# Masking of the first low-rank projection: PSUM banks 6 and 7 read one whole bank per Vector instruction, with semaphore counts to match

A Trainium2 kernel in raw Bass, reviewed for correctness before it was run.

## The reference

~~~python
import numpy as np
import jax
import jax.numpy as jnp
def _softmax(x, axis=-1):
    return jax.nn.softmax(x, axis=axis)
def _gelu(x):
    return jax.nn.gelu(x, approximate=True)
def _silu(x):
    return jax.nn.silu(x)
def _sigmoid(x):
    return jax.nn.sigmoid(x)
def _layernorm(x, axis=-1, eps=1e-05):
    m = jnp.mean(x, axis=axis, keepdims=True)
    v = jnp.var(x, axis=axis, keepdims=True)
    return (x - m) / jnp.sqrt(v + eps)
def _scatter_add(tgt, idx, src, axis=0):
    return tgt.at[idx].add(src)
def _segment_sum(src, seg, n):
    return jax.ops.segment_sum(src, seg, n)
kernel_name = 'mk_adaln_ffn_d2_seqx_r8_5cb313'
def setup_inputs(seed: int=0):
    np.random.seed(seed)
    _w = jnp.asarray
    def _rec_inputs():
        import jax
        import jax.numpy as jnp
        _rk = jax.random.key(seed)
        x = 7.22e-05 + 1 * jax.random.normal(jax.random.fold_in(_rk, 1), (8, 128, 512), jnp.float32)
        _lenS = 128 - jax.random.randint(jax.random.fold_in(_rk, 7), (8,), 0, max(1, 128 // 4) + 1, jnp.int32)
        _lenS2 = 128 - jax.random.randint(jax.random.fold_in(_rk, 8), (8,), 0, max(1, 128 // 4) + 1, jnp.int32)
        itok_B_2_6 = jax.random.randint(jax.random.fold_in(_rk, 11), (8,), 2, 7, jnp.int32)
        condB_coeff = 0.00219231 + 0.0100837 * jax.random.normal(jax.random.fold_in(_rk, 12), (8,), jnp.float32)
        _validS = jnp.arange(128)[None, :] < _lenS[:, None]
        _validS2 = jnp.arange(128)[None, :] < _lenS2[:, None]
        _causal = jnp.tril(jnp.ones((128, 128), dtype=bool))
        mask_Bx4096x4096_ik1 = jnp.where(jnp.ones((8, 512, 512), dtype=bool), 1, 0).astype(jnp.int32)
        return (x, itok_B_2_6, condB_coeff, mask_Bx4096x4096_ik1)
    x, itok_B_2_6, condB_coeff, mask_Bx4096x4096_ik1 = _rec_inputs()
    def _L0_cond_setup():
        import jax, jax.numpy as jnp
        import numpy as np
        B, N, H, F = (4, 64, 512, 1376)
        L, R, RANK = (1, 16, 16)
        SCALE = 0.5
        key = jax.random.key(seed)
        ks = jax.random.split(key, 12)
        nrm = lambda k, shape, fan: jax.random.normal(k, shape, jnp.float32) * fan ** (-0.5)
        inp = {'x': jax.random.normal(ks[0], (B, N, H), jnp.float32), 'W_gate': nrm(ks[1], (F, H), H), 'W_up': nrm(ks[2], (F, H), H), 'W_down': nrm(ks[3], (H, F), F), 'A_gate': nrm(ks[4], (L, R, RANK, H), H), 'B_gate': nrm(ks[5], (L, R, F, RANK), RANK), 'A_up': nrm(ks[6], (L, R, RANK, H), H), 'B_up': nrm(ks[7], (L, R, F, RANK), RANK), 'A_down': nrm(ks[8], (L, R, RANK, F), F), 'B_down': nrm(ks[9], (L, R, H, RANK), RANK), 'lora_indices': jax.random.randint(ks[10], (B,), 0, R), 'layer_idx': 0}
        return inp
    _L0_cond_all = _L0_cond_setup()
    _L0_cond_in = {k: v for k, v in _L0_cond_all.items() if k in ('W_gate', 'W_up', 'W_down', 'A_gate', 'B_gate', 'A_up', 'B_up', 'A_down', 'B_down')}
    del _L0_cond_all
    def _L0_ffn_setup():
        import jax, jax.numpy as jnp
        import numpy as np
        B_, S, D_IN, D_OUT = (4, 256, 512, 512)
        N, RANK, ALPHA = (8, 16, 32)
        SCALE = ALPHA / RANK
        key = jax.random.key(seed)
        kx, ka, kb, kw, kbias = jax.random.split(key, 5)
        x = jax.random.normal(kx, (B_, S, D_IN), dtype=jnp.float32)
        lora_A = jax.random.normal(ka, (N, RANK, D_IN), dtype=jnp.float32) * (1.0 / np.sqrt(D_IN))
        lora_B = jax.random.normal(kb, (N, D_OUT, RANK), dtype=jnp.float32) * (1.0 / np.sqrt(RANK))
        W = jax.random.normal(kw, (D_OUT, D_IN), dtype=jnp.float32) * (1.0 / np.sqrt(D_IN))
        bias = jax.random.normal(kbias, (D_OUT,), dtype=jnp.float32) * 0.01
        lora_weights = jnp.full((N,), 1.0 / N, dtype=jnp.float32)
        return {'x': x, 'lora_A': lora_A, 'lora_B': lora_B, 'W': W, 'bias': bias, 'lora_weights': lora_weights}
    _L0_ffn_all = _L0_ffn_setup()
    _L0_ffn_in = {k: v for k, v in _L0_ffn_all.items() if k in ('lora_A', 'lora_B', 'W', 'bias', 'lora_weights')}
    del _L0_ffn_all
    def _L1_cond_setup():
        import jax, jax.numpy as jnp
        import numpy as np
        B, S, D_IN, D_OUT = (4, 64, 512, 512)
        key = jax.random.key(seed)
        k1, k2, k3, k4, k5 = jax.random.split(key, 5)
        hidden_states = jax.random.normal(k1, (B, S, D_IN), dtype=jnp.float32)
        W = jax.random.normal(k2, (D_OUT, D_IN), dtype=jnp.float32) * 0.02
        b = jax.random.normal(k3, (D_OUT,), dtype=jnp.float32) * 0.02
        coeff = jax.random.normal(k4, (B,), dtype=jnp.float32) * 0.01
        mask = jax.random.randint(k5, (B, D_IN, D_OUT), 0, 2, dtype=jnp.int32)
        return {'hidden_states': hidden_states, 'W': W, 'b': b, 'coeff': coeff, 'mask': mask}
    _L1_cond_all = _L1_cond_setup()
    _L1_cond_in = {k: v for k, v in _L1_cond_all.items() if k in ('W', 'b')}
    del _L1_cond_all
    def _L1_ffn_setup():
        import jax, jax.numpy as jnp
        import numpy as np
        BATCH, SEQ, D = (2, 256, 512)
        K, TOPK, RANK = (64, 16, 16)
        ALPHA = 32.0
        SCALING = ALPHA / RANK
        key = jax.random.key(seed)
        k1, k2, k3, k4 = jax.random.split(key, 4)
        x = jax.random.normal(k1, (BATCH, SEQ, D), dtype=jnp.float32)
        A = jax.random.normal(k2, (K, RANK, D), dtype=jnp.float32) * 0.02
        B = jax.random.normal(k3, (K, D, RANK), dtype=jnp.float32) * 0.02
        Wr = jax.random.normal(k4, (K, D), dtype=jnp.float32) * 0.02
        return {'x': x, 'A': A, 'B': B, 'Wr': Wr}
    _L1_ffn_all = _L1_ffn_setup()
    _L1_ffn_in = {k: v for k, v in _L1_ffn_all.items() if k in ('A', 'B', 'Wr')}
    del _L1_ffn_all
    return {'x': x, 'itok_B_2_6': itok_B_2_6, 'condB_coeff': condB_coeff, 'mask_Bx4096x4096_ik1': mask_Bx4096x4096_ik1, 'L0_cond_W_gate': _L0_cond_in['W_gate'], 'L0_cond_W_up': _L0_cond_in['W_up'], 'L0_cond_W_down': _L0_cond_in['W_down'], 'L0_cond_A_gate': _L0_cond_in['A_gate'], 'L0_cond_B_gate': _L0_cond_in['B_gate'], 'L0_cond_A_up': _L0_cond_in['A_up'], 'L0_cond_B_up': _L0_cond_in['B_up'], 'L0_cond_A_down': _L0_cond_in['A_down'], 'L0_cond_B_down': _L0_cond_in['B_down'], 'L0_ffn_lora_A': _L0_ffn_in['lora_A'], 'L0_ffn_lora_B': _L0_ffn_in['lora_B'], 'L0_ffn_W': _L0_ffn_in['W'], 'L0_ffn_bias': _L0_ffn_in['bias'], 'L0_ffn_lora_weights': _L0_ffn_in['lora_weights'], 'L1_cond_W': _L1_cond_in['W'], 'L1_cond_b': _L1_cond_in['b'], 'L1_ffn_A': _L1_ffn_in['A'], 'L1_ffn_B': _L1_ffn_in['B'], 'L1_ffn_Wr': _L1_ffn_in['Wr']}
def reference(x, itok_B_2_6, condB_coeff, mask_Bx4096x4096_ik1, L0_cond_W_gate, L0_cond_W_up, L0_cond_W_down, L0_cond_A_gate, L0_cond_B_gate, L0_cond_A_up, L0_cond_B_up, L0_cond_A_down, L0_cond_B_down, L0_ffn_lora_A, L0_ffn_lora_B, L0_ffn_W, L0_ffn_bias, L0_ffn_lora_weights, L1_cond_W, L1_cond_b, L1_ffn_A, L1_ffn_B, L1_ffn_Wr):
    import jax
    import jax.numpy as jnp
    def _L0_cond_ref(x, W_gate, W_up, W_down, A_gate, B_gate, A_up, B_up, A_down, B_down, lora_indices, layer_idx):
        import jax, jax.numpy as jnp
        import numpy as np
        B, N, H, F = (4, 64, 512, 1376)
        L, R, RANK = (1, 16, 16)
        SCALE = 0.5
        def lora_add(base, inp, A, B):
            Ab = A[layer_idx][lora_indices]
            Bb = B[layer_idx][lora_indices]
            t = jnp.einsum('bri,bni->bnr', Ab, inp)
            return base + jnp.einsum('bor,bnr->bno', Bb, t) * SCALE
        gate = lora_add(jnp.einsum('bnh,fh->bnf', x, W_gate), x, A_gate, B_gate)
        up = lora_add(jnp.einsum('bnh,fh->bnf', x, W_up), x, A_up, B_up)
        act = jax.nn.silu(gate) * up
        down = lora_add(jnp.einsum('bnf,hf->bnh', act, W_down), act, A_down, B_down)
        return down
    def _L0_ffn_ref(x, lora_A, lora_B, W, bias, lora_weights):
        import jax, jax.numpy as jnp
        import numpy as np
        B_, S, D_IN, D_OUT = (4, 256, 512, 512)
        N, RANK, ALPHA = (8, 16, 32)
        SCALE = ALPHA / RANK
        h = jnp.einsum('bsd,nrd->nbsr', x, lora_A)
        coef = (SCALE * lora_weights)[:, None, None]
        lora_out = jnp.einsum('nbsr,nor->bso', h, lora_B * coef)
        base = jnp.einsum('bsd,od->bso', x, W) + bias
        return base + lora_out
    def _L1_cond_ref(hidden_states, W, b, coeff, mask):
        import jax, jax.numpy as jnp
        import numpy as np
        B, S, D_IN, D_OUT = (4, 64, 512, 512)
        output = jnp.einsum('bsi,oi->bso', hidden_states, W) + b
        sign = (2 * mask - 1).astype(hidden_states.dtype)
        diff = jnp.einsum('bsi,bio->bso', hidden_states, sign)
        return output + diff * coeff[:, None, None]
    def _L1_ffn_ref(x, A, B, Wr):
        import jax, jax.numpy as jnp
        import numpy as np
        BATCH, SEQ, D = (2, 256, 512)
        K, TOPK, RANK = (64, 16, 16)
        ALPHA = 32.0
        SCALING = ALPHA / RANK
        prefix = x.shape[:-1]
        xf = x.reshape(-1, x.shape[-1])
        N = xf.shape[0]
        scores = xf @ Wr.T
        top_vals, top_idx = jax.lax.top_k(scores, TOPK)
        gates = jax.nn.softmax(top_vals, axis=-1)
        G = jnp.zeros((N, K), xf.dtype).at[jnp.arange(N)[:, None], top_idx].set(gates)
        h = jnp.einsum('nd,krd->nkr', xf, A)
        out = jnp.einsum('nkr,kdr->nd', h * G[:, :, None], B)
        return (out * SCALING).reshape(*prefix, -1)
    x = x + _L0_ffn_ref(_L0_cond_ref(x, L0_cond_W_gate, L0_cond_W_up, L0_cond_W_down, L0_cond_A_gate, L0_cond_B_gate, L0_cond_A_up, L0_cond_B_up, L0_cond_A_down, L0_cond_B_down, itok_B_2_6, 0), L0_ffn_lora_A, L0_ffn_lora_B, L0_ffn_W, L0_ffn_bias, L0_ffn_lora_weights)
    x = x + _L1_ffn_ref(_L1_cond_ref(x, L1_cond_W, L1_cond_b, condB_coeff, mask_Bx4096x4096_ik1), L1_ffn_A, L1_ffn_B, L1_ffn_Wr)
    return x
_drawn_inputs = setup_inputs
def setup_inputs(seed=0):
    import zlib
    import numpy as np
    out = dict(_drawn_inputs(seed))
    spreads = {'L0_ffn_lora_weights': (0.125, 0.2)}
    factors = {'condB_coeff': 8.0,
     'L0_ffn_bias': 8.0,
     'L1_cond_W': 6.255,
     'L1_cond_b': 8.0,
     'L1_ffn_A': 5.869,
     'L1_ffn_B': 5.862,
     'L1_ffn_Wr': 6.591}
    for name, (base, spread) in spreads.items():
        noise = np.random.default_rng([zlib.crc32(name.encode()), seed]).standard_normal(out[name].shape)
        drawn = base * np.exp(spread * noise) if base else spread * noise
        out[name] = jnp.asarray(drawn.astype(out[name].dtype))
    for name, factor in factors.items():
        out[name] = (out[name] * factor).astype(out[name].dtype)
    return out
~~~

## The kernel before

This version failed with a data race:

~~~text
PsumBankConflict: PSUM bank conflict (core 0): DVE READ(ps) and the earlier PE WRITE(ps) both use PSUM bank 6, partitions 0-31, and nothing orders them: the earlier instruction is PE instruction #98 and engine DVE is only synchronized with PE instructions through #90. Two engines may not access one 2048-byte PSUM bank within the same 32-partition quadrant at the same time, reads included and whether or not their bytes overlap (here partitions 0-127 on PE and 0-127 on DVE): the bank is one single-ported RAM per partition and the hardware does not arbitrate. On trn2 the NEFF runs to completion and NRT reports TRAINIUM_NC_ERROR_TYPE_PSUM_COLLISION (NRT_EXEC_COMPLETED_WITH_ERR, code 1004), a colliding read can return corrupted data and a colliding Activation or DVE write is mostly dropped; measured for every pairing of a PE write, an Activation read or write and a DVE read or write in one block, clean across quadrants and across banks. Order the two with a semaphore wait, or put them on different banks. (neuron-cc's scheduler fences such pairs, in a pass concourse does not run; Tile serializes the accesses to each PSUM bank.)
Prior Instruction I-1921 :  PE Matmult out=[dt.float32@ps_set+3328:[[4096, 128], [1, 256]]] in=[dt.float32r@x_hl_63_set+7424:[[8192, 128], [1, 256]], dt.float32r@a_st_77_set+1664:[[2048, 128], [1, 128]]] start_tensor_calc=False stop_tensor_calc=True tile_size=(128, 128) tile_position=(0, 0)  update:S[t_ready]++1
[cut]
~~~

Parts that the change does not touch are left out, as marked.

~~~python
from contextlib import ExitStack
import numpy as np
import concourse.bass as bass
from concourse import mybir
F32 = mybir.dt.float32
F32R = mybir.dt.float32r
I32 = mybir.dt.int32
ALU = mybir.AluOpType
ACT = mybir.ActivationFunctionType
AX_X = mybir.AxisListType.X
P = 128
BATCH, SEQ, D = 8, 128, 512
T = BATCH * SEQ
KD = D // P
HALF = T // 2
PAIR = 2 * SEQ
NPAIR = BATCH // 2
F = 1376
FT = -(-F // P)
FPAD = FT * P
RANK = 16
ADAPTERS = 16
LORA_SCALE = 0.5
FFN_SCALE = 2.0
MOE_SCALE = 2.0
EXPERTS = 64
TOPK = 16
JT = EXPERTS * RANK // P
PREP = 5
DVE_SPLITS = 4
WC_RAW = 4
W0_AFTER = ((0, 1), (2,), (3,), ())
NEG = -3.0e38
WARM_UP = 10
AD_LOADS_AFTER = 3
AD_SPLITS_AFTER = (5, 6, 7, 8)
KB = 1024
AM_SLOTS = 4
H_ORDER = [(j + dj, s) for j in range(0, JT, AM_SLOTS) for s in range(2) for dj in range(AM_SLOTS)]
HALF_TAIL = len(H_ORDER) - AM_SLOTS
def build(nc, x_t, itok, itok_rows, row_base, coeff, mask_w, w_gu, w_dn, a_gu, a_dn, b_gu, b_dn,
          lora_a, lora_b, lora_w, w0_t, bias0, w1_t, bias1, wr_t, a_moe, b_moe, consts, out):
    with ExitStack() as ctx:
        base = -(-nc.sbuf_base // 32) * 32
        def sem(name):
            return ctx.enter_context(nc.semaphore(name))
        def at(name, shape, dtype, offset):
            return nc.alloc_sbuf_tensor_at(name, shape, dtype, offset=base + offset)
        R_CONST = 0
        R_X = R_CONST + 11 * KB // 4
        R_U = R_X + 32 * KB
        R_T = R_U + 40 * KB
        R_S = R_T + 8 * KB
        R_AD = R_S + 4 * KB
        R_ACT = R_AD + 32 * KB
        assert base + R_ACT + 88 * KB <= nc.sbuf_usable_end
        const_sb = at("const_sb", [P, 448], F32, R_CONST)
        block_mask = const_sb[:, 0:PAIR]
        ident = const_sb[:, PAIR:PAIR + P]
        ident2 = const_sb[:, PAIR + P:PAIR + P + EXPERTS]
        small = R_CONST + 448 * 4
        bias0_sb = at("bias0_sb", [P, KD], F32, small)
# ... lines 63 to 80 left out
        b_st = slots("b_st", [P, NPAIR, 2, P], F32R, 16 * KB)
        t_st = at("t_st", [P, NPAIR, 2, PAIR], F32R, R_T)
        glu = at("glu", [P, 2, HALF], F32, R_S)
        act = at("act", [P, FT * 2 * T], F32R, R_ACT)
# ... lines 85 to 87 left out
        a_st = at("a_st", [P, KD * NPAIR, 2, 2, 32], F32R, st + 20 * KB)
        t_raw = at("t_raw", [P, NPAIR, PAIR], F32, st + 28 * KB)
        warm = at("warm", [P, P + 1], F32, st + 32 * KB)
        ad_st = at("ad_st", [P, FT * NPAIR, 4, 32], F32R, R_AD)
# ... lines 92 to 95 left out
        bd_st = at("bd_st", [P, NPAIR, D], F32R, R_X + 24 * KB)
        td_st = at("td_st", [P, NPAIR, PAIR], F32R, R_T)
        td_raw = at("td_raw", [P, NPAIR, PAIR], F32, R_S)
        d_hl = at("d_hl", [P, 2, KD, T], F32R, R_U)
        la_hl = at("la_hl", [P, 2, D], F32R, R_U + 20 * KB)
# ... lines 101 to 131 left out
        ps = ctx.enter_context(nc.psum_tensor("ps", [P, 8, 512], F32))
# ... lines 133 to 153 left out
        a_hi, a_lo = sem("a_hi"), sem("a_lo")
        t_ready, t_masked, t_hi, t_lo = sem("t_ready"), sem("t_masked"), sem("t_hi"), sem("t_lo")
        gate_ready, up_ready = sem("gate_ready"), sem("up_ready")
        silu_done, glu_done, act_hi, act_lo = sem("silu_done"), sem("glu_done"), sem("act_hi"), sem("act_lo")
# ... lines 158 to 275 left out
        def _(pool):
# ... lines 277 to 281 left out
            pool.wait_ge(dma_rows, 32)
            nc.gpsimd.tensor_scalar(itok_first[:], itok_own[:], RANK, None, ALU.mult).then_inc(row_step, 1)
            pool.wait_ge(row_step, 1)
            nc.gpsimd.tensor_tensor(row_of[:], row_sb[:], itok_first[:].unsqueeze(1).broadcast_to([P, FT, NPAIR]),
                                    ALU.add).then_inc(row_step, 1)
            pool.wait_ge(row_step, 2)
# ... lines 288 to 298 left out
            def split_ad(b):
                own = ad_st[:].rearrange("q (f p) c r -> q f p c r", p=NPAIR)[:, :, b // 2]
                nc.gpsimd.tensor_copy(own[:, :, 0:3, ranks(b)],
                                      ad_raw[:, b].unsqueeze(2).broadcast_to([P, FT, 3, RANK])).then_inc(ad_hi, 1)
                pool.wait_ge(ad_hi, b + 1)
                nc.gpsimd.tensor_tensor(own[:, :, 3, ranks(b)], ad_raw[:, b],
# ... lines 305 to 329 left out
            for b in range(DVE_SPLITS, BATCH):
                pool.wait_ge(wc_hi, b + 1)
                wc, wc_split = wc_raw[b % WC_RAW], wc_hl[b % PREP]
                nc.gpsimd.tensor_tensor(wc_split[:, 1], wc[:], wc_split[:, 0].bitcast(F32),
                                        ALU.subtract).then_inc(wc_lo_late, 1)
            def am_low(j):
                pool.wait_ge(am_hi, j + 1)
                nc.gpsimd.tensor_tensor(am_hl[:, j % AM_SLOTS, 1], am_raw[:, j % 2], am_hl[:, j % AM_SLOTS, 0].bitcast(F32),
                                        ALU.subtract).then_inc(am_lo, 1)
            def bm_low(o):
                pool.wait_ge(bm_hi, o + 1)
                nc.gpsimd.tensor_tensor(bm_hl[:, o % 2, 1], bm_raw[:, o % 2], bm_hl[:, o % 2, 0].bitcast(F32),
                                        ALU.subtract).then_inc(bm_lo, 1)
            for j in range(JT):
                am_low(j)
            for o in range(KD):
                bm_low(o)
        @block.scalar
        def _(act_e):
            def copy(out, in_):
                return nc.scalar.activation(out, in_, ACT.Copy)
            def x_high(k, s):
                if s == 0:
                    act_e.wait_ge(dma_x0[k], 16)
                else:
                    act_e.wait_ge(dma_x1[k], 16)
                half = slice(s * HALF, s * HALF + HALF)
                copy(x_hl[:, 0, k, half], x_raw[:, k, half]).then_inc(x_hi, 1)
            def split_w(f, slot, use):
                act_e.wait_ge(dma_w[slot], 16 * (use - 1))
                if isinstance(f, int) and f == 2:
                    act_e.wait_ge(w0_used, 1)
                else:
                    act_e.wait_ge(up_ready, 2 * f - 2)
                copy(w_hl[slot][:, 0], w_raw[slot][:]).then_inc(w_hi, 1)
            def split_b(f, slot, use):
                act_e.wait_ge(dma_b[slot], 64 * use)
                copy(b_st[slot][:], b_raw[slot][:]).then_inc(b_hi, 1)
            def split(f, slot, use):
                split_w(f, slot, use)
                split_b(f, slot, use)
            def evacuate(f, bank, first=False):
                for s in range(2):
                    act_e.wait_ge(gate_ready, 2 * f + s + 1)
                    if not first:
                        act_e.wait_ge(act_lo, 2 * f + s - 1)
                    nc.scalar.activation(glu[:, s], ps[:, 4 * bank + 2 * s], ACT.Silu).then_inc(silu_done, 1)
                    act_e.wait_ge(glu_done, 2 * f + s + 1)
                    copy(act[:, bass.ds(f * (2 * T) + s * HALF, HALF)], glu[:, s]).then_inc(act_hi, 1)
            for k in range(2):
                act_e.dma_start(w_raw[0][:, k], w_gu[0, :, k]).then_inc(dma_w_chunk[k], 16)
            act_e.wait_ge(warm_set, 1)
            nc.scalar.activation(warm[:, P:P + 1], warm[:, 0:1], ACT.Silu)
            def w_first_high(u, k):
                if u == 0:
                    act_e.wait_ge(dma_w_chunk[k], 16)
                else:
                    act_e.wait_ge(dma_w_second, 16)
                copy(w_hl[u][:, 0, k], w_raw[u][:, k]).then_inc(w_hi, 1)
            for k in range(KD):
                x_high(k, 0)
                w_first_high(0, k)
            for k in range(KD):
                w_first_high(1, k)
            for k in range(KD):
                x_high(k, 1)
            act_e.wait_ge(dma_a, 16 * BATCH)
            for m in range(2):
                for par in range(2):
                    copy(a_part(a_st, m, 0, par), a_own(m, par)).then_inc(a_hi, 1)
            split_b(0, 0, 1)
            split_b(1, 1, 1)
            split_w(2, 0, 2)
            for g in range(2):
                two = slice(2 * g, 2 * g + 2)
                act_e.wait_ge(t_masked, 2 * g + 2)
                copy(t_st[0:64, two, 0], t_raw[0:64, two]).then_inc(t_hi, 1)
                copy(t_st[64:128, two, 1], t_raw[64:128, two]).then_inc(t_hi, 1)
                copy(t_st[64:96, two, 0], t_raw[0:32, two]).then_inc(t_hi, 1)
                copy(t_st[0:32, two, 1], t_raw[64:96, two]).then_inc(t_hi, 1)
            split_b(2, 0, 2)
            evacuate(0, 0, first=True)
            evacuate(1, 1)
            with act_e.Fori(0, (FT - 3) // 2) as i:
                for u in range(2):
                    split(2 * i + 3 + u, 1 - u, i + 2 + u)
                    evacuate(2 * i + 2 + u, u)
            act_e.wait_ge(up_ready, 2 * FT - 2)
            act_e.wait_ge(dma_lora, 32)
            copy(la_hl[:, 0], la_raw[:]).then_inc(lora_hi, 1)
            act_e.wait_ge(lb_scaled, 1)
            copy(lb_hl[:, 0], lb_raw[:]).then_inc(lora_hi, 1)
            evacuate(FT - 1, 0)
            def wd_high(f):
                act_e.wait_ge(dma_wd[f % 2], 16 * (f // 2 + 1))
                if f < 2:
                    act_e.wait_ge(up_ready, 2 * FT)
                else:
                    act_e.wait_ge(down_tiles, f - 1)
                copy(wd_hl[:, f % 2, 0], wd_raw[:, f % 2]).then_inc(wd_hi, 1)
            def form(b):
                act_e.wait_ge(dma_mask[b % WC_RAW], 16 * (b // WC_RAW + 1))
                act_e.wait_ge(coeff_done, 2)
                wc = wc_raw[b % WC_RAW]
                nc.scalar.activation(wc[:], wc[:].bitcast(I32), ACT.Identity, bias=coeff_neg[:, b:b + 1],
                                     scale=coeff2[:, b:b + 1]).then_inc(wc_formed, 1)
            def wc_high(b):
                act_e.wait_ge(wc_added, b + 1)
                if b < 3:
                    act_e.wait_ge(down_tiles, 2 * b + 2)
                elif b == 3:
                    act_e.wait_ge(d_ready, 2 * KD)
                elif b == 4:
                    act_e.wait_ge(x2_ready, 2 * KD)
                else:
                    act_e.wait_ge(c_ready, b - PREP + 1)
                copy(wc_hl[b % PREP][:, 0], wc_raw[b % WC_RAW][:]).then_inc(wc_hi, 1)
            def xs_high(b):
                act_e.wait_ge(x2_done, KD if b < BATCH // 2 else 2 * KD)
                if b >= 2:
                    act_e.wait_ge(c_ready, b - 1)
                copy(xs_hl[:, b % 2, 0], x2[:, :, b * SEQ:b * SEQ + SEQ]).then_inc(xs_hi, 1)
            def ct_high(b):
                act_e.wait_ge(ct_ready, b + 1)
                copy(c_hl[:, 0, :, b * SEQ:b * SEQ + SEQ],
                     ps[:, 2 + b % 2].rearrange("p (o t) -> p o t", t=SEQ)).then_inc(ct_hi, 1)
            def am_high(j):
                act_e.wait_ge(dma_am[j % 2], 16 * (j // 2 + 1))
                if j < AM_SLOTS:
                    act_e.wait_ge(c_ready, 5)
                else:
                    act_e.wait_ge(h_ready, H_ORDER.index((j - AM_SLOTS, 1)) + 1)
                copy(am_hl[:, j % AM_SLOTS, 0], am_raw[:, j % 2]).then_inc(am_hi, 1)
            def s_copy(s):
                act_e.wait_ge(s_ready, s + 1)
                copy(s_sb[:], ps[:, 4]).then_inc(s_copied, 1)
            def exponent(s):
                act_e.wait_ge(shifted, s + 1)
                nc.scalar.activation(expo[:], expo[:], ACT.Exp).then_inc(exp_done, 1)
            def gate_copy(s):
                act_e.wait_ge(gate_tr, s + 1)
                copy(gate_x[:, s], ps[:, 6]).then_inc(late_banks_free, 2)
            wd_high(0)
            wd_high(1)
            for k in range(KD):
                act_e.wait_ge(w0_sum, k + 1)
                copy(w0_hl[:, 0, k], w0_raw[:, k]).then_inc(w0_hi, 1)
            for p in range(NPAIR):
                act_e.wait_ge(td_masked, p + 1)
                copy(td_st[:, p], td_raw[:, p]).then_inc(td_hi, 1)
            act_e.wait_ge(dma_bd, 64)
# ... lines 481 to 505 left out
                    wc_high(b + PREP)
                if b == 6:
                    am_high(0)
                    am_high(1)
                if b == 5:
                    s_copy(0)
            ct_high(BATCH - 1)
            exponent(0)
            am_high(2)
            am_high(3)
            def hg_high(n):
                j, s = H_ORDER[n]
                act_e.wait_ge(hg_mul, n + 1)
                copy(hg[j // 2][:, j % 2, 0, s * HALF:s * HALF + HALF], hg_raw[:, n % 2]).then_inc(hg_hi, 1)
            def bm_high(o):
                act_e.wait_ge(dma_bm[o % 2], 16 * (o // 2 + 1))
                if o >= 2:
                    act_e.wait_ge(o_ready, 2 * o - 2)
                copy(bm_hl[:, o % 2, 0], bm_raw[:, o % 2]).then_inc(bm_hi, 1)
            s_copy(1)
            gate_copy(0)
            exponent(1)
            for n in range(4):
                hg_high(n)
            gate_copy(1)
            for n in range(4, 2 * JT):
                if 4 <= n < 8:
                    am_high(n)
                hg_high(n)
                if n in (8, 10):
                    bm_high((n - 8) // 2)
            for o in range(2, KD):
                bm_high(o)
        @block.vector
        def _(dve):
            def low(out, whole, high):
                return nc.vector.tensor_tensor(out, whole, high.bitcast(F32), ALU.subtract)
            def x_low(k, s):
                n = KD * s + k
                dve.wait_ge(x_hi, n + 1)
                half = slice(s * HALF, s * HALF + HALF)
                low(x_hl[:, 1, k, half], x_raw[:, k, half], x_hl[:, 0, k, half]).then_inc(x_lo, 1)
            def w_low(f, slot):
                dve.wait_ge(w_hi, 2 * KD + f - 1)
                low(w_hl[slot][:, 1], w_raw[slot][:], w_hl[slot][:, 0]).then_inc(w_lo, 1)
            def b_low(f, slot):
                dve.wait_ge(b_hi, f + 1)
                for m, rows in enumerate((slice(64, 96), slice(0, 32))):
                    low(b_st[slot][rows, :, m], b_raw[slot][rows, :, m], b_st[slot][rows, :, m]).then_inc(b_lo, 1)
            def evacuate(f, bank):
                for s in range(2):
                    dve.wait_ge(silu_done, 2 * f + s + 1)
                    dve.wait_ge(up_ready, 2 * f + s + 1)
                    done = nc.vector.tensor_tensor(glu[:, s], glu[:, s], ps[:, 4 * bank + 2 * s + 1], ALU.mult)
                    done.then_inc(glu_done, 1)
                    dve.wait_ge(act_hi, 2 * f + s + 1)
                    low(act[:, bass.ds(f * (2 * T) + T + s * HALF, HALF)], glu[:, s],
                        act[:, bass.ds(f * (2 * T) + s * HALF, HALF)]).then_inc(act_lo, 1)
            nc.vector.memset(warm[:], 0.0).then_inc(warm_set, 1)
            def w_first_low(u, k):
                dve.wait_ge(w_hi, KD * u + k + 1)
                low(w_hl[u][:, 1, k], w_raw[u][:, k], w_hl[u][:, 0, k]).then_inc(w_lo, 1)
            for k in range(KD):
                x_low(k, 0)
                w_first_low(0, k)
            for k in range(KD):
                w_first_low(1, k)
            for k in range(KD):
                x_low(k, 1)
            for m in range(2):
                for par in range(2):
                    dve.wait_ge(a_hi, 2 * m + par + 1)
                    low(a_part(a_st, m, 1, par), a_own(m, par), a_part(a_st, m, 0, par)).then_inc(a_lo, 1)
            b_low(0, 0)
            dve.wait_ge(dma_const, 16)
            def t_mask(p):
                dve.wait_ge(t_ready, p + 1)
                nc.vector.tensor_tensor(t_raw[:, p], ps[:, 6 + p // 2, PAIR * (p % 2):PAIR * (p % 2) + PAIR], block_mask, ALU.mult).then_inc(t_masked, 1)
            def t_low(g):
                two = slice(2 * g, 2 * g + 2)
                dve.wait_ge(t_hi, 4 * g + 2)
                low(t_st[96:128, two, 0], t_raw[0:32, two], t_st[0:32, two, 0]).then_inc(t_lo, 1)
                low(t_st[32:64, two, 1], t_raw[64:96, two], t_st[64:96, two, 1]).then_inc(t_lo, 1)
            for p in range(NPAIR):
                t_mask(p)
            w_low(2, 0)
            for g in range(2):
                t_low(g)
            b_low(1, 1)
            b_low(2, 0)
            evacuate(0, 0)
            evacuate(1, 1)
            with dve.Fori(0, (FT - 3) // 2) as i:
                for u in range(2):
                    w_low(2 * i + 3 + u, 1 - u)
                    b_low(2 * i + 3 + u, 1 - u)
                    evacuate(2 * i + 2 + u, u)
            dve.wait_ge(dma_small, 48)
            dve.wait_ge(dma_lora, 32)
            nc.vector.tensor_scalar(lb_raw[:], lb_raw[:], lora_w_sb[:, 0:1], FFN_SCALE, ALU.mult,
                                    ALU.mult).then_inc(lb_scaled, 1)
            dve.wait_ge(lora_hi, 1)
            low(la_hl[:, 1], la_raw[:], la_hl[:, 0]).then_inc(lora_lo, 1)
            dve.wait_ge(lora_hi, 2)
            low(lb_hl[:, 1], lb_raw[:], lb_hl[:, 0]).then_inc(lora_lo, 1)
            nc.vector.tensor_scalar(coeff2[:], coeff_sb[:], 2.0, None, ALU.mult).then_inc(coeff_done, 1)
            nc.vector.tensor_scalar(coeff_neg[:], coeff_sb[:], -1.0, None, ALU.mult).then_inc(coeff_done, 1)
            evacuate(FT - 1, 0)
            def wd_low(f):
                dve.wait_ge(wd_hi, f + 1)
                low(wd_hl[:, f % 2, 1], wd_raw[:, f % 2], wd_hl[:, f % 2, 0]).then_inc(wd_lo, 1)
            wd_low(0)
            wd_low(1)
            dve.wait_ge(act_lo, 2 * FT)
            dve.wait_ge(dma_ffn_w, 16)
            for p in range(NPAIR):
                dve.wait_ge(td_ready, p + 1)
                nc.vector.tensor_tensor(td_raw[:, p], ps[:, 4 + p, 0:PAIR], block_mask, ALU.mult).then_inc(td_masked, 1)
                for k in W0_AFTER[p]:
                    dve.wait_ge(w0_ready, k + 1)
                    nc.vector.tensor_tensor(w0_raw[:, k], w0_raw[:, k], ps[:, k % 2], ALU.add).then_inc(w0_sum, 1)
            for p in range(NPAIR):
                dve.wait_ge(td_hi, p + 1)
                low(td_st[32:64, p], td_raw[32:64, p], td_st[32:64, p]).then_inc(td_lo, 1)
            for k in range(KD):
                dve.wait_ge(w0_hi, k + 1)
                low(w0_hl[:, 1, k], w0_raw[:, k], w0_hl[:, 0, k]).then_inc(w0_lo, 1)
            dve.wait_ge(bd_hi, 1)
            low(bd_st[64:96], bd_raw[64:96], bd_st[64:96]).then_inc(bd_lo, 1)
            def x2_add(s):
                dve.wait_ge(dma_x2[s], 16)
                for o in range(KD):
                    half = slice(s * HALF, s * HALF + HALF)
                    dve.wait_ge(x2_ready, KD * s + o + 1)
                    nc.vector.scalar_tensor_tensor(x2[:, o, half], ps[:, 4 * s + o], bias0_sb[:, o:o + 1],
                                                   x2[:, o, half], ALU.add, ALU.add).then_inc(x2_done, 1)
            def wc_low(b):
                dve.wait_ge(wc_hi, b + 1)
                low(wc_hl[b % PREP][:, 1], wc_raw[b % WC_RAW][:], wc_hl[b % PREP][:, 0]).then_inc(wc_lo, 1)
            def xs_low(b):
                dve.wait_ge(xs_hi, b + 1)
                low(xs_hl[:, b % 2, 1], x2[:, :, b * SEQ:b * SEQ + SEQ], xs_hl[:, b % 2, 0]).then_inc(xs_lo, 1)
            def c_bias(b):
                dve.wait_ge(c_ready, b + 1)
                if b >= 2:
                    dve.wait_ge(ct_ready, b - 1)
                nc.vector.tensor_tensor(c_tok[:, b % 2], ps[:, b % 2], bias1_sb[:], ALU.add).then_inc(c_done, 1)
            def ct_low(b):
                dve.wait_ge(ct_hi, b + 1)
                cols = slice(b * SEQ, b * SEQ + SEQ)
                low(c_hl[:, 1, :, cols], ps[:, 2 + b % 2].rearrange("p (o t) -> p o t", t=SEQ),
                    c_hl[:, 0, :, cols]).then_inc(ct_lo, 1)
            steps = [0]
            def step(ins):
                steps[0] += 1
                ins.then_inc(top_step, 1)
                dve.wait_ge(top_step, steps[0])
            def route_first8(s):
                dve.wait_ge(score_ready, s + 1)
                step(nc.vector.tensor_copy(score[:], ps[:, 5, 0:4 * EXPERTS].rearrange("p (t e) -> p t e", t=4)))
                for t in range(4):
                    last = nc.vector.max(top8[:, t, 0], score[:, t])
                step(last)
                nc.vector.tensor_tensor(expo[:], score[:], top8[:, :, 0, 0:1].broadcast_to([P, 4, EXPERTS]),
                                        ALU.subtract).then_inc(shifted, 1)
                for t in range(4):
                    last = nc.vector.match_replace(left1[:, t], top8[:, t, 0], score[:, t], NEG)
                step(last)
            def route_next8():
                for t in range(4):
                    last = nc.vector.max(top8[:, t, 1], left1[:, t])
                step(last)
                for t in range(4):
                    last = nc.vector.match_replace(left2[:, t], top8[:, t, 1], left1[:, t], NEG)
                step(last)
                step(nc.vector.tensor_tensor(left2[:], left2[:], score[:], ALU.not_equal))
            def route_gates(s):
                dve.wait_ge(exp_done, s + 1)
                step(nc.vector.tensor_tensor(left1[:], expo[:], left2[:], ALU.mult))
                step(nc.vector.tensor_reduce(gate_sum[:], left1[:], AX_X, ALU.add))
                step(nc.vector.reciprocal(gate_inv[:], gate_sum[:]))
                if s:
                    dve.wait_ge(gate_tr, s)
                for t in range(4):
                    last = nc.vector.tensor_scalar(
                        gate2[:, t], left1[:, t].unsqueeze(1).broadcast_to([P, 2, EXPERTS]),
                        gate_inv[:, t:t + 1], MOE_SCALE, ALU.mult, ALU.mult)
                last.then_inc(gate_done, 1)
            for f in range(2, FT):
# ... lines 695 to 721 left out
            def hg_gate(n):
# ... lines 723 to 725 left out
                if n >= 2:
                    dve.wait_ge(hg_hi, n - 1)
                    dve.wait_ge(hg_lo, n - 1)
                nc.vector.tensor_tensor(hg_raw[:, n % 2], ps[:, n % 4], gate_x[:, s],
                                        ALU.mult).then_inc(hg_mul, 1)
            def hg_low(n):
                j, s = H_ORDER[n]
# ... lines 733 to 739 left out
            route_next8()
            hg_low(1)
            hg_gate(2)
            route_gates(1)
            hg_low(2)
            hg_gate(3)
            hg_low(3)
            for n in range(4, 2 * JT):
                hg_gate(n)
                if n >= 5:
                    hg_low(n - 1)
            hg_low(2 * JT - 1)
            for n in range(2 * KD):
                o, s = n // 2, n % 2
                half = slice(s * HALF, s * HALF + HALF)
                dve.wait_ge(o_ready, n + 1)
                nc.vector.tensor_tensor(x2[:, o, half], ps[:, 4 + n % 4], x2[:, o, half], ALU.add)\
                    .then_inc(late_banks_free, 1)
        @block.tensor
        def _(pe):
            def mm3(out, w_high, w_low, m_high, m_low, start, stop):
                nc.tensor.matmul(out, w_high, m_high, start=start, stop=False)
                nc.tensor.matmul(out, w_high, m_low, start=False, stop=False)
                return nc.tensor.matmul(out, w_low, m_high, start=False, stop=stop)
            def halves(s):
                return slice(s * HALF, s * HALF + HALF)
            def project(slot, bank, m, s, first=False, part=range(KD)):
                for k in part:
                    if first:
                        pe.wait_ge(x_hi, KD * s + k + 1)
                        pe.wait_ge(x_lo, KD * s + k + 1)
                    last = mm3(ps[:, 4 * bank + 2 * s + m], w_hl[slot][:, 0, k, m], w_hl[slot][:, 1, k, m],
                               x_hl[:, 0, k, halves(s)], x_hl[:, 1, k, halves(s)], k == 0, False)
                return last
            def adapt(slot, bank, m, s):
                for h in range(2):
                    last = nc.tensor.matmul(ps[:, 4 * bank + 2 * s + m, h * PAIR:h * PAIR + PAIR],
                                            b_st[slot][:, 2 * s + h, m], t_st[:, 2 * s + h, m],
                                            start=False, stop=h == 1)
                last.then_inc(up_ready if m else gate_ready, 1)
            pe.wait_ge(warm_set, 1)
            for _ in range(WARM_UP):
                nc.tensor.matmul(ps[:, 7, 0:P], warm[:, 0:P], warm[:, 0:P], start=True, stop=True)
            def project_first(u, k):
                pe.wait_ge(w_hi, KD * u + k + 1)
                pe.wait_ge(x_hi, k + 1)
                for m in range(2):
                    nc.tensor.matmul(ps[:, 4 * u + m], w_hl[u][:, 0, k, m], x_hl[:, 0, k, halves(0)],
                                     start=k == 0, stop=False)
                pe.wait_ge(x_lo, k + 1)
                for m in range(2):
                    nc.tensor.matmul(ps[:, 4 * u + m], w_hl[u][:, 0, k, m], x_hl[:, 1, k, halves(0)],
                                     start=False, stop=False)
                pe.wait_ge(w_lo, KD * u + k + 1)
                for m in range(2):
                    nc.tensor.matmul(ps[:, 4 * u + m], w_hl[u][:, 1, k, m], x_hl[:, 0, k, halves(0)],
                                     start=False, stop=False)
            for u in range(2):
                for k in range(KD):
                    project_first(u, k)
            for k in range(KD):
                for m in range(2):
                    last = project(0, 0, m, 1, first=True, part=range(k, k + 1))
            last.then_inc(w0_used, 1)
            pe.wait_ge(a_hi, 4)
            pe.wait_ge(a_lo, 4)
            for p in range(NPAIR):
                cols = slice(p * PAIR, p * PAIR + PAIR)
                for k in range(KD):
                    stack = a_st[:, NPAIR * k + p].rearrange("p m h r -> p (m h r)")
                    for h in range(2):
                        last = nc.tensor.matmul(ps[:, 6 + p // 2, PAIR * (p % 2):PAIR * (p % 2) + PAIR], stack, x_hl[:, h, k, cols],
                                                start=(k == 0 and h == 0), stop=(k == KD - 1 and h == 1))
                last.then_inc(t_ready, 1)
            for m in range(2):
                pe.wait_ge(t_masked, 2 * m + 2)
                project(1, 1, m, 1)
            pe.wait_ge(b_hi, 1)
            pe.wait_ge(b_lo, 2)
            for s in range(2):
                pe.wait_ge(t_hi, 4 * s + 4)
                pe.wait_ge(t_lo, 2 * s + 2)
                for m in range(2):
                    adapt(0, 0, m, s)
            pe.wait_ge(b_hi, 2)
            pe.wait_ge(b_lo, 4)
            for s in range(2):
                for m in range(2):
                    adapt(1, 1, m, s)
            def tile_half(f, u, s):
                pe.wait_ge(silu_done, 2 * f + s - 3)
                project(u, u, 0, s)
                if s == 0:
                    pe.wait_ge(b_hi, f + 1)
                    pe.wait_ge(b_lo, 2 * f + 2)
                adapt(u, u, 0, s)
                pe.wait_ge(glu_done, 2 * f + s - 3)
                project(u, u, 1, s)
                adapt(u, u, 1, s)
            with pe.Fori(0, (FT - 3) // 2) as i:
                for u in range(2):
                    f = 2 * i + 2 + u
                    pe.wait_ge(w_hi, 2 * KD + f - 1)
                    pe.wait_ge(w_lo, 2 * KD + f - 1)
                    tile_half(f, u, 0)
                    tile_half(f, u, 1)
            pe.wait_ge(w_hi, 2 * KD + FT - 2)
            pe.wait_ge(w_lo, 2 * KD + FT - 2)
            for s in range(2):
                tile_half(FT - 1, 0, s)
            def act_part(f, h, lo, n):
                at0 = f * 2 * T + h * T + lo
                return act[:, at0:at0 + n]
            pe.wait_ge(ad_hi, BATCH)
            pe.wait_ge(ad_lo, BATCH)
            pe.wait_ge(glu_done, 2 * FT - 2)
            for p in range(NPAIR):
                for f in range(FT):
                    pe.wait_ge(act_hi, 2 * f + p // 2 + 1)
                    pe.wait_ge(act_lo, 2 * f + p // 2 + 1)
                    stack = ad_st[:, NPAIR * f + p].rearrange("p c r -> p (c r)")
                    for h in range(2):
                        last = nc.tensor.matmul(ps[:, 4 + p, 0:PAIR], stack,
                                                act_part(f, h, p * PAIR, PAIR),
                                                start=(f == 0 and h == 0), stop=(f == FT - 1 and h == 1))
                last.then_inc(td_ready, 1)
                if p == 0:
                    pe.wait_ge(lora_hi, 2)
                    pe.wait_ge(lora_lo, 2)
                    pe.wait_ge(glu_done, 2 * FT - 1)
                for k in W0_AFTER[p]:
                    if k >= 2:
                        pe.wait_ge(w0_sum, k - 1)
                    cols = slice(k * P, k * P + P)
                    mm3(ps[:, k % 2], la_hl[:, 0, cols], la_hl[:, 1, cols], lb_hl[:, 0], lb_hl[:, 1], True,
                        True).then_inc(w0_ready, 1)
            pe.wait_ge(glu_done, 2 * FT)
            for f in range(FT):
                pe.wait_ge(wd_hi, f + 1)
                pe.wait_ge(wd_lo, f + 1)
                for s in range(2):
                    if f == 0:
                        if s == 0:
                            pe.wait_ge(w0_sum, KD)
                        else:
                            pe.wait_ge(td_masked, NPAIR)
                    for o in range(KD):
                        cols = slice(o * P, o * P + P)
                        last = mm3(ps[:, 4 * s + o], wd_hl[:, f % 2, 0, cols], wd_hl[:, f % 2, 1, cols],
                                   act_part(f, 0, s * HALF, HALF), act_part(f, 1, s * HALF, HALF), f == 0, False)
                        if f == FT - 1:
# ... lines 891 to 894 left out
                            for h in range(2):
                                last = nc.tensor.matmul(ps[:, 4 * s + o, h * PAIR:h * PAIR + PAIR],
                                                        bd_st[:, 2 * s + h, cols], td_st[:, 2 * s + h],
                                                        start=False, stop=h == 1)
# ... lines 899 to 1008 left out
def constants():
    row, col = np.arange(P)[:, None], np.arange(PAIR)[None, :]
    own = (row % 32) // RANK == col // SEQ
    eye = np.eye(P)
    return np.concatenate([LORA_SCALE * own, eye, eye[:, :EXPERTS] + eye[:, EXPERTS:]], 1).astype(np.float32)
def rows_of_tiles():
    row = np.arange(P)[:, None, None] % RANK
    tile = ADAPTERS * RANK * np.arange(FT)[None, :, None]
    return np.broadcast_to(row + tile, (P, FT, NPAIR)).astype(np.int32)
def features_first(w, tiles):
    return w.T.reshape(tiles, P, -1).transpose(1, 0, 2)
def kernel(x, itok_B_2_6, condB_coeff, mask_Bx4096x4096_ik1, L0_cond_W_gate, L0_cond_W_up, L0_cond_W_down,
# ... lines 1021 to 1036 left out
    ins = {
        "x_t": features_first(a["x"].reshape(T, D), KD),
        "itok": a["itok_B_2_6"].reshape(1, BATCH),
        "itok_rows": np.tile(np.repeat(a["itok_B_2_6"].reshape(NPAIR, 2).T, RANK, axis=0), (4, 1)),
# ... lines 1041 to 1064 left out
    args = [nc.dram_tensor(k, v.shape, mybir.dt.from_np(v.dtype), kind="ExternalInput").ap() for k, v in ins.items()]
    out = nc.dram_tensor("out", (KD, P, T), F32, kind="ExternalOutput").ap()
# ... lines 1067 to 1070 left out
~~~

## The change

The adapter projections of the four sequence pairs are packed two to a PSUM bank, in banks 6 and 7. The Vector engine now waits until both pairs of a bank are finished, then masks the whole bank in one `tensor_tensor` with the block mask broadcast over the pair axis. `t_masked` therefore counts banks instead of pairs. The Scalar engine's copies and the Tensor engine's reuse of the two banks wait for the new counts.

~~~diff
--- before.py
+++ after.py
@@ -401,9 +401,9 @@
             split_b(1, 1, 1)
             split_w(2, 0, 2)
             for g in range(2):
                 two = slice(2 * g, 2 * g + 2)
-                act_e.wait_ge(t_masked, 2 * g + 2)
+                act_e.wait_ge(t_masked, g + 1)
                 copy(t_st[0:64, two, 0], t_raw[0:64, two]).then_inc(t_hi, 1)
                 copy(t_st[64:128, two, 1], t_raw[64:128, two]).then_inc(t_hi, 1)
                 copy(t_st[64:96, two, 0], t_raw[0:32, two]).then_inc(t_hi, 1)
                 copy(t_st[0:32, two, 1], t_raw[64:96, two]).then_inc(t_hi, 1)
@@ -577,18 +577,19 @@
                     dve.wait_ge(a_hi, 2 * m + par + 1)
                     low(a_part(a_st, m, 1, par), a_own(m, par), a_part(a_st, m, 0, par)).then_inc(a_lo, 1)
             b_low(0, 0)
             dve.wait_ge(dma_const, 16)
-            def t_mask(p):
-                dve.wait_ge(t_ready, p + 1)
-                nc.vector.tensor_tensor(t_raw[:, p], ps[:, 6 + p // 2, PAIR * (p % 2):PAIR * (p % 2) + PAIR], block_mask, ALU.mult).then_inc(t_masked, 1)
+            def t_mask(g):
+                dve.wait_ge(t_ready, 2 * g + 2)
+                nc.vector.tensor_tensor(t_raw[:, 2 * g:2 * g + 2], ps[:, 6 + g].rearrange("q (p n) -> q p n", p=2),
+                                        block_mask.unsqueeze(1).broadcast_to([P, 2, PAIR]), ALU.mult).then_inc(t_masked, 1)
             def t_low(g):
                 two = slice(2 * g, 2 * g + 2)
                 dve.wait_ge(t_hi, 4 * g + 2)
                 low(t_st[96:128, two, 0], t_raw[0:32, two], t_st[0:32, two, 0]).then_inc(t_lo, 1)
                 low(t_st[32:64, two, 1], t_raw[64:96, two], t_st[64:96, two, 1]).then_inc(t_lo, 1)
-            for p in range(NPAIR):
-                t_mask(p)
+            for g in range(2):
+                t_mask(g)
             w_low(2, 0)
             for g in range(2):
                 t_low(g)
             b_low(1, 1)
@@ -811,9 +812,9 @@
                         last = nc.tensor.matmul(ps[:, 6 + p // 2, PAIR * (p % 2):PAIR * (p % 2) + PAIR], stack, x_hl[:, h, k, cols],
                                                 start=(k == 0 and h == 0), stop=(k == KD - 1 and h == 1))
                 last.then_inc(t_ready, 1)
             for m in range(2):
-                pe.wait_ge(t_masked, 2 * m + 2)
+                pe.wait_ge(t_masked, m + 1)
                 project(1, 1, m, 1)
             pe.wait_ge(b_hi, 1)
             pe.wait_ge(b_lo, 2)
             for s in range(2):
~~~

## The check

The check is the build for the chip, then a run in the instruction-level simulator with its race detector on. The run must end, and the outputs must be finite and agree with the reference within bounds. The ways it can end:

A. it passes
B. a data race: two accesses to the same memory (SBUF, PSUM or DRAM) that nothing orders, a PSUM bank conflict among them
C. a semaphore race: a wait that different increments can meet, or an increment or clear that is not ordered with a wait and can change what the wait sees
D. deadlock or hang: instructions wait on each other for ever, whether the build finds the cycle, the simulator stops, or the run times out
E. NaN or inf turns up in an output or on the way
F. wrong values: finite, but they differ from the reference by more than the check allows
G. a read of memory that was never written or still holds another tile's data, or an access out of bounds
H. the build refuses the kernel: no space, an operand or instruction that the hardware rules do not allow, or a check of the builder such as low-precision accumulation
I. the chip stops the program with an error

## The review, before the run

**Banks 6 and 7, the changed place.** PE writes pairs 0 and 1 into bank 6 and pairs 2 and 3 into bank 7, raising `t_ready` to 1, 2, 3, 4.
- `dve.wait_ge(t_ready, 2 * g + 2)` gives 2 for bank 6 and 4 for bank 7, so the read follows the last write to that bank. In the reported error DVE had seen PE only through #90 (pair 0) while #98 (pair 1) wrote the same bank.
- While DVE reads bank 6, PE may write bank 7, which is a different bank.
- The next writers are `project(1, 1, m, 1)`, in bank 4+2+m. `pe.wait_ge(t_masked, m + 1)` gives 1 before bank 6 and 2 before bank 7, so both directions are ordered.
- The warm-up also uses bank 7, but only PE touches it then.

**Written bits.** Pair 1's `start` clears the bits of the whole bank, including pair 0's half. Pair 0's group has already stopped. The PSUM page of the Trainium skill says only the bits are cleared and the data stays, so the later read of both halves is sound. `project` then starts a fresh group over all 512 columns, so the `start=False` `adapt` matmuls accumulate onto set bits.

**Counts.** `t_masked` now ends at 2. Its visible waits are ACT's `g + 1` and PE's `m + 1`, each 1 then 2. `t_hi` still rises by 4 and `t_lo` by 2 per group, matching `4 * g + 2`, `4 * s + 4` and `2 * s + 2`. A forgotten wait for 4 in the omitted lines would hang. None is expected: `t_raw` is staging written only by DVE here.

**Cycle check.**
- DVE reaches `t_mask` after `b_low(0, 0)`, which needs `b_hi` 1; ACT gives that before any `t_masked` wait.
- PE runs all four pairs without needing `t_masked`.
- `w_low(2, 0)` needs `w_hi` 9, from `split_w(2, 0, 2)`, which waits only for its load and `w0_used`; ACT issues it before the t copies.
- No cycle appears.

**Shapes.** `ps[:, 6 + g]` is [128, 512], viewed as [128, 2, 256]. The mask is [128, 256] broadcast to [128, 2, 256], and the output slice of `t_raw` is [128, 2, 256]. The mask is the same for every pair, so the values are unchanged. There is one PSUM input and one SBUF input, all fp32. The same view and broadcast calls appear elsewhere in the kernel.

**`t_raw` and `t_st`.** ACT reads two pairs after the single instruction that writes both. `t_low` reads `t_raw` and the high rows behind `t_hi`, after copies 1 and 2. Copies 3 and 4 write other partitions than `t_low` does.

**Later PSUM use.** In the tile loop, `silu_done >= 2f+s-3` and `glu_done >= 2f+s-3` are exactly the evacuations of tile f-2 in the same bank. The down-adapter phase waits for `glu_done` 20, which frees banks 4 to 7. The later overwrites wait for `w0_sum` and `td_masked`. These are safe.

**Least trusted place.** `split_b(2, 0, 2)` rewrites `b_st[0]`, which PE reads in `adapt(0, 0, m, s)`. ACT's own waits there are, besides `dma_w[0] >= 16`, `dma_b[0] >= 128`, `w0_used` and `t_masked`, and none follows `adapt(0)`. `split_w(2)` takes the `w0_used` branch instead of `up_ready`. The order must come from the gate on the second `b_raw[0]` load, which is not shown. If that gate is only `b_lo`, ACT's write races PE's read. The earlier failure came before this point, so it neither confirms nor excludes the hazard. The change does not touch it.

**Numerics.** The high/low splitting is untouched, and every `t_st` row that the K=128 adapt reads is filled.

Chances: A 0.76, B 0.12, C 0.02, D 0.04, E 0.01, F 0.02, G 0.01, H 0.015, I 0.005.

Forecast: A

## The result

The version failed with a data race.

~~~text
RaceCondition: Single-core race (core 0)
READ(b_st0_70) without proper synchronization with prior op WRITE(b_st0_70) which is Activation instruction #35, but this READ is only synchronized with Activation instructions through #30.
Prior Instruction I-824 : ACT Activation wait:S[dma_b0]>=128 out=[dt.float32r@b_st0_70_set:[[1024, 128], [1, 1024]]] in=[dt.float32@b_raw0_68_set:[[1024, 128], [1, 1024]], 0, 1, 0] func=ActivationFunctionType.Copy  update:S[b_hi]++1
Current Instruction I-1964 :  PE Matmult wait:S[t_lo]>=2 out=[dt.float32@ps_set:[[4096, 128], [1, 256]]] in=[dt.float32r@t_st_72_set:[[2048, 128], [1, 256]], dt.float32r@b_st0_70_set:[[1024, 128], [1, 128]]] start_tensor_calc=False stop_tensor_calc=False tile_size=(128, 128) tile_position=(0, 0) 
~~~

## The repair

A later version passed the same check. Against the failing version:

~~~diff
--- before.py
+++ after.py
@@ -362,26 +362,29 @@
                 else:
                     act_e.wait_ge(up_ready, 2 * f - 2)
                 copy(w_hl[slot][:, 0], w_raw[slot][:]).then_inc(w_hi, 1)
             def split_b(f, slot, use):
                 act_e.wait_ge(dma_b[slot], 64 * use)
                 copy(b_st[slot][:], b_raw[slot][:]).then_inc(b_hi, 1)
             def split(f, slot, use):
                 split_w(f, slot, use)
                 split_b(f, slot, use)
-            def evacuate(f, bank, first=False):
+            def silu(f, s, bank):
+                act_e.wait_ge(gate_ready, 2 * f + s + 1)
+                nc.scalar.activation(glu[:, s], ps[:, 4 * bank + 2 * s], ACT.Silu).then_inc(silu_done, 1)
+            def act_high(f, s):
+                act_e.wait_ge(glu_done, 2 * f + s + 1)
+                copy(act[:, bass.ds(f * (2 * T) + s * HALF, HALF)], glu[:, s]).then_inc(act_hi, 1)
+            def evacuate(f, bank):
                 for s in range(2):
-                    act_e.wait_ge(gate_ready, 2 * f + s + 1)
-                    if not first:
-                        act_e.wait_ge(act_lo, 2 * f + s - 1)
-                    nc.scalar.activation(glu[:, s], ps[:, 4 * bank + 2 * s], ACT.Silu).then_inc(silu_done, 1)
-                    act_e.wait_ge(glu_done, 2 * f + s + 1)
-                    copy(act[:, bass.ds(f * (2 * T) + s * HALF, HALF)], glu[:, s]).then_inc(act_hi, 1)
+                    act_e.wait_ge(act_lo, 2 * f + s - 1)
+                    silu(f, s, bank)
+                    act_high(f, s)
             for k in range(2):
                 act_e.dma_start(w_raw[0][:, k], w_gu[0, :, k]).then_inc(dma_w_chunk[k], 16)
             act_e.wait_ge(warm_set, 1)
             nc.scalar.activation(warm[:, P:P + 1], warm[:, 0:1], ACT.Silu)
             def w_first_high(u, k):
                 if u == 0:
                     act_e.wait_ge(dma_w_chunk[k], 16)
                 else:
                     act_e.wait_ge(dma_w_second, 16)
@@ -401,20 +404,24 @@
             split_b(1, 1, 1)
             split_w(2, 0, 2)
             for g in range(2):
                 two = slice(2 * g, 2 * g + 2)
                 act_e.wait_ge(t_masked, g + 1)
                 copy(t_st[0:64, two, 0], t_raw[0:64, two]).then_inc(t_hi, 1)
                 copy(t_st[64:128, two, 1], t_raw[64:128, two]).then_inc(t_hi, 1)
                 copy(t_st[64:96, two, 0], t_raw[0:32, two]).then_inc(t_hi, 1)
                 copy(t_st[0:32, two, 1], t_raw[64:96, two]).then_inc(t_hi, 1)
+            for s in range(2):
+                silu(0, s, 0)
+            act_e.wait_ge(up_ready, 2)
             split_b(2, 0, 2)
-            evacuate(0, 0, first=True)
+            for s in range(2):
+                act_high(0, s)
             evacuate(1, 1)
             with act_e.Fori(0, (FT - 3) // 2) as i:
                 for u in range(2):
                     split(2 * i + 3 + u, 1 - u, i + 2 + u)
                     evacuate(2 * i + 2 + u, u)
             act_e.wait_ge(up_ready, 2 * FT - 2)
             act_e.wait_ge(dma_lora, 32)
             copy(la_hl[:, 0], la_raw[:]).then_inc(lora_hi, 1)
             act_e.wait_ge(lb_scaled, 1)
@@ -546,27 +553,31 @@
                 half = slice(s * HALF, s * HALF + HALF)
                 low(x_hl[:, 1, k, half], x_raw[:, k, half], x_hl[:, 0, k, half]).then_inc(x_lo, 1)
             def w_low(f, slot):
                 dve.wait_ge(w_hi, 2 * KD + f - 1)
                 low(w_hl[slot][:, 1], w_raw[slot][:], w_hl[slot][:, 0]).then_inc(w_lo, 1)
             def b_low(f, slot):
                 dve.wait_ge(b_hi, f + 1)
                 for m, rows in enumerate((slice(64, 96), slice(0, 32))):
                     low(b_st[slot][rows, :, m], b_raw[slot][rows, :, m], b_st[slot][rows, :, m]).then_inc(b_lo, 1)
+            def gate(f, s, bank):
+                dve.wait_ge(silu_done, 2 * f + s + 1)
+                dve.wait_ge(up_ready, 2 * f + s + 1)
+                nc.vector.tensor_tensor(glu[:, s], glu[:, s], ps[:, 4 * bank + 2 * s + 1],
+                                        ALU.mult).then_inc(glu_done, 1)
+            def act_low(f, s):
+                dve.wait_ge(act_hi, 2 * f + s + 1)
+                low(act[:, bass.ds(f * (2 * T) + T + s * HALF, HALF)], glu[:, s],
+                    act[:, bass.ds(f * (2 * T) + s * HALF, HALF)]).then_inc(act_lo, 1)
             def evacuate(f, bank):
                 for s in range(2):
-                    dve.wait_ge(silu_done, 2 * f + s + 1)
-                    dve.wait_ge(up_ready, 2 * f + s + 1)
-                    done = nc.vector.tensor_tensor(glu[:, s], glu[:, s], ps[:, 4 * bank + 2 * s + 1], ALU.mult)
-                    done.then_inc(glu_done, 1)
-                    dve.wait_ge(act_hi, 2 * f + s + 1)
-                    low(act[:, bass.ds(f * (2 * T) + T + s * HALF, HALF)], glu[:, s],
-                        act[:, bass.ds(f * (2 * T) + s * HALF, HALF)]).then_inc(act_lo, 1)
+                    gate(f, s, bank)
+                    act_low(f, s)
             nc.vector.memset(warm[:], 0.0).then_inc(warm_set, 1)
             def w_first_low(u, k):
                 dve.wait_ge(w_hi, KD * u + k + 1)
                 low(w_hl[u][:, 1, k], w_raw[u][:, k], w_hl[u][:, 0, k]).then_inc(w_lo, 1)
             for k in range(KD):
                 x_low(k, 0)
                 w_first_low(0, k)
             for k in range(KD):
                 w_first_low(1, k)
@@ -587,20 +598,23 @@
                 dve.wait_ge(t_hi, 4 * g + 2)
                 low(t_st[96:128, two, 0], t_raw[0:32, two], t_st[0:32, two, 0]).then_inc(t_lo, 1)
                 low(t_st[32:64, two, 1], t_raw[64:96, two], t_st[64:96, two, 1]).then_inc(t_lo, 1)
             for g in range(2):
                 t_mask(g)
             w_low(2, 0)
             for g in range(2):
                 t_low(g)
             b_low(1, 1)
+            for s in range(2):
+                gate(0, s, 0)
             b_low(2, 0)
-            evacuate(0, 0)
+            for s in range(2):
+                act_low(0, s)
             evacuate(1, 1)
             with dve.Fori(0, (FT - 3) // 2) as i:
                 for u in range(2):
                     w_low(2 * i + 3 + u, 1 - u)
                     b_low(2 * i + 3 + u, 1 - u)
                     evacuate(2 * i + 2 + u, u)
             dve.wait_ge(dma_small, 48)
             dve.wait_ge(dma_lora, 32)
             nc.vector.tensor_scalar(lb_raw[:], lb_raw[:], lora_w_sb[:, 0:1], FFN_SCALE, ALU.mult,
~~~

## Which parts matter

Each of these was run through the same check:

- only the part of the repair at lines 555 to 563 (from `def evacuate(f, bank):`) of the failing version: failed with a data race, as before
- the repair without its part at lines 596 to 597 (from `b_low(2, 0)`) of the failing version: passed the check

## Why

**The fault.** Three places in code the change does not touch cause it.

- ACT: `split_b(2, 0, 2)`, which waits only for `act_e.wait_ge(dma_b[slot], 64 * use)`, here 128, and then copies over all of `b_st[0]`.
- ACT: `if isinstance(f, int) and f == 2: act_e.wait_ge(w0_used, 1)`, the special branch of `split_w`.
- PE: `adapt(0, 0, m, s)`, which still reads tile 0's factors from `b_st[0]`.

**How the message arises.** Counting two DMA starts, the warm-up activation, eight first x and w copies, four w copies of slot 1, four x copies, four a copies, two `split_b` and one `split_w` gives 26 ACT instructions. The four `t_st` copies of g=0 are then #27 to #30, those of g=1 are #31 to #34, and `split_b(2, 0, 2)` is #35. The tool's `wait:S[dma_b0]>=128` and `update:S[b_hi]++1` confirm that instruction.

The PE matmul in the report writes the start of `ps` and reads the start of `t_st` and `b_st0`. It waits on `t_lo >= 2`, so it is the first matmul of `adapt(0, 0, 0, 0)`. Its newest news of ACT is `t_hi >= 4`, which is #30.

In the other direction, ACT's last PE-derived knowledge is `w0_used` and, through DVE, `t_masked` 2. PE raises everything behind those before it reaches `adapt(0)`. After #34 ACT waits only for the load before #35, while PE, between `t_masked` 2 and `adapt(0)`, has `project(1, 1, 1, 1)` to do and must wait for `t_lo`. The tool lists the write as the prior operation, so the simulator had taken ACT's write for tile 2 before PE's read for tile 0.

The gate on the second load of `b_raw[0]` is left out above. The report implies that it does not wait for `adapt(0)`, since otherwise #35 could not precede the read.

For later tiles `split` calls `split_w` first, and its `up_ready >= 2 * f - 2` also protects `b_st`. At f=2 that value would be 2. The `w0_used` branch covers `w_hl[0]` but drops the protection of `b_st[0]`.

**What the change did.** It put DVE's mask read after both pairs of the bank. The conflict on bank 6 is no longer reported, and the run gets as far as `adapt(0)`. The racing lines were the same in the version before; whether that version would also have raced here is not run.

**The repair.** The curing line is `act_e.wait_ge(up_ready, 2)` before `split_b(2, 0, 2)`. `up_ready` reaches 2 on the last matmul of `adapt(0, 0, 1, 1)`, the final reader of tile 0's `b_st[0]`. Matmuls complete in order, so all earlier reads are done too. DVE's `b_low(2, 0)` follows through `b_hi >= 3`. This is a real ordering and does not merely silence the check.

The moved `silu(0, s, 0)` calls give ACT work before the wait. By themselves they reach only `gate_ready` 2, which `adapt(0, 0, 0, 1)` raises, one `adapt` call too early.

The runs of parts show two things. The split of DVE's `evacuate` into `gate` and `act_low`, alone, still races. The DVE reorder around `b_low(2, 0)` can be left out and the version passes.

Adding only the `up_ready` wait before `split_b(2, 0, 2)` should be the smallest cure; not run. Its sources need nothing that ACT does after that point, so no cycle is visible. The runs do not separate that wait from the moved activations.

## On a chip

It could do harm: the Trainium skill's architecture overview says engines run in parallel, synchronise only through semaphores, and that unsynchronised access to the same memory is a real hazard. PE could multiply tile 0's projections by tile 2's adapter factors, or by a mix, giving finite wrong values with nothing in the code to raise an error. Whether a given chip run loses the race depends on timing that nothing above measures.

## The review in hindsight

The review named the cause exactly and forecast another letter. It wrote that ACT's waits before `split_b(2, 0, 2)` are, besides `dma_w[0] >= 16`, "`dma_b[0] >= 128`, `w0_used` and `t_masked`, and none follows `adapt(0)`", and that `split_w(2)` takes the `w0_used` branch.

The step that went wrong came next: "The order must come from the gate on the second `b_raw[0]` load, which is not shown." That assumed the hidden gate supplied an order. The gate itself cannot be held against the review, but the printed code argued against it.

PE never reads `b_raw` in the code shown. A reload of that buffer naturally waits for its readers, the ACT copy and DVE's `b_low`, and neither follows `adapt(0)`.

The general branch `up_ready, 2 * f - 2` comes just before `split_b` in `split`, so in the loop it orders the `b_st` overwrite as well. At f=2 it would give 2, the value of the missing wait, though inside `split_w(2, 0, 2)`, ahead of the `t_st` copies that `adapt(0)` needs, it would deadlock. Seeing one branch guard two buffers and its replacement guard one should have moved most of the weight from A to B.

The review also said rightly that the earlier failure neither confirmed nor excluded the hazard. The 0.12 for B was then too low for a place with no visible ordering.

Its checks of the changed lines fit the outcome: the passing repair keeps them all.

## What to carry to other kernels

When a wait is special-cased for one trip, list every buffer that the general wait protected and check that the replacement covers each; here `w0_used` covered `w_hl[0]` and left `b_st[0]` open. For a slot that is filled by a copy, the load's semaphore by itself shows that the staging buffer is full, not that the last consumer of the destination slot is done. After one race report is cured, review the unchanged code that runs after it as well: here the next report came from lines that the change had not touched.
